# A change to a kernel

A Trainium2 kernel in raw Bass. Each change is traced through the code before it is run; then its result is given, and at the end why.

## The inputs

From the reference program:

~~~python
kernel_name = 'mk_adj_ffn_d1_adj_r2_2343b5'
~~~

The reference program's inputs, by name, type and shape:

~~~text
x: float32 [2048, 512]
adj: float32 [2048, 2048]
L0_gnn_W: float32 [8, 512, 64]
L0_gnn_a1: float32 [8, 64]
L0_gnn_a2: float32 [8, 64]
L0_gnn_W1: float32 [256, 512]
L0_gnn_b1: float32 [256]
L0_gnn_W2: float32 [128, 256]
L0_gnn_b2: float32 [128]
L0_gnn_W3: float32 [256, 128]
L0_gnn_b3: float32 [256]
L0_gnn_W4: float32 [512, 256]
L0_gnn_b4: float32 [512]
L0_ffn_gate_W: float32 [512, 8]
L0_ffn_gate_b: float32 [8]
L0_ffn_expert_W: float32 [8, 512, 512]
L0_ffn_expert_b: float32 [8, 512]
~~~

## The kernel

This version passes the check below. Parts that the changes do not touch are left out, as marked.

~~~python
from contextlib import ExitStack
import concourse.bass as bass
from concourse import mybir
ALU = mybir.AluOpType
ACT = mybir.ActivationFunctionType
AX = mybir.AxisListType
F32 = mybir.dt.float32
F32R = mybir.dt.float32r
BF16 = mybir.dt.bfloat16
RMAX = bass.bass_isa.ReduceOp.max
P = 128
N = 2048
F = 512
H = 8
D = 64
DX = D + 1
NT = N // P
KF = F // P
CH = 512
NC = N // CH
TC = CH // P
E = 8
# ... lines 23 to 25 left out
F1, F2, F3 = 256, 128, 256
ALPHA = 0.2
LN_EPS = 1e-5
# ... lines 29 to 40 stand in the diff
            return whole.enter_context(nc.semaphore(name))
        carried = sem("carried")
# ... lines 43 to 51 stand in the diff
        steep_d = sb(attention, "steep_d", [P, NT, H])
        s_rows3 = sb(attention, "s_rows3", [96, N], BF16)
        pick = sb(attention, "pick", [96, H + 1, P], BF16)
        adj_in = sb(attention, "adj_in", [P, 2, CH])
        rows = adj_bf[0:2 * H, 1].rearrange("p t i -> p (t i)").bitcast(F32)[:, 0:N]
        with ExitStack() as st:
            xs = sb(st, "xs", [P, NT, F])
            xt_hi = sb(st, "xt_hi", [P, 2, KF, CH], F32R)
            xt_lo = sb(st, "xt_lo", [P, 2, KF, CH], F32R)
# ... lines 61 to 87 left out
            with nc.Block() as block:
# ... lines 89 to 178 left out
                def _(pe):
                    pe.wait_ge(id_in, 16)
                    def turn(k):
                        for u in range(TC):
                            pe.wait_ge(xn_done, k * TC + u + 1)
                            for f in range(KF):
                                mm = pe.transpose(p_x[:, f, u * P:(u + 1) * P],
                                                  xn[:, u, f * P:(f + 1) * P], id_sb[:])
                                if u == TC - 1:
                                    mm.then_inc(xt_done, 1)
                    def products(k, b, first):
# ... lines 190 to 192 left out
                        for n, (l, r) in enumerate([(wa_hi, xt_hi), (wa_hi, xt_lo), (wa_lo, xt_hi)]):
                            for f in range(KF):
                                mm = pe.matmul(p_rows[:], l[:, f, :], r[:, b, f, :], start=(n + f == 0), stop=(n == 2 and f == KF - 1))
# ... lines 196 to 225 left out
            ones = sb(st, "ones", [P, P])
# ... lines 227 to 332 left out
        RB = 2
        HT = NG * TC
        with ExitStack() as st:
# ... lines 336 to 348 left out
            DXX = 2 * PARTS * DX
# ... lines 350 to 355 left out
            with nc.Block() as block:
# ... lines 357 to 391 left out
                def _(act):
                    act.sem_inc(relu_done, 2 * NG * JG)
                    def body(n, c, h, hb, cb):
                        act.wait_ge(s_ready, n + 1)
                        for g in range(NG):
                            act.wait_ge(m1_used, n * NG + g + 1)
                            act.wait_ge(m0_ready, n * NG + g + 1)
                            for j in range(JG):
                                t = g * JG + j
                                act.activation(m1[:, g, j, :], p_s[:, hb, :], ACT.Relu, scale=STEEP,
                                               bias=steep_d[:, t, bass.ds(h, 1)]).then_inc(relu_done, 1)
                    heads(act, body)
                @block.vector
                def _(dve):
# ... lines 406 to 413 left out
                    def body(n, c, h, hb, cb):
                        dve.wait_ge(conv_done, c * (NT // 2) + 1)
                        for g in range(NG):
                            edges = adj_bf[:, cb, g * JG:(g + 1) * JG, :]
                            dve.wait_ge(relu_done, (n * NG + g) * JG + (2 * NG + 1) * JG)
                            dve.tensor_tensor(m1[:, g], m1[:, g], edges, ALU.min).then_inc(m1_ready, 1)
                            dve.wait_ge(tiles_done, (n * NG + g) * TC + TC)
                            dve.wait_ge(m1_ready, n * NG + g + 1)
                            dve.tensor_tensor(m0[:, g % RB], edges, m1[:, g], ALU.subtract).then_inc(m0_ready, 1)
                            if g == 0:
                                evacuate(n, hb)
# ... lines 425 to 427 left out
                def _(pe):
# ... lines 429 to 434 left out
                    def body(n, c, h, hb, cb):
                        for g in range(NG):
                            if g == 1:
                                pe.wait_ge(relu_done, n * NG * JG + 2 * NG * JG)
                                pe.matmul(p_s[:, 1 - hb, :], pick[:, bass.ds(h + 1, 1), :].rearrange("p a c -> p (a c)"),
                                          s_rows3[:, bass.ds(c * CH, CH)], start=True, stop=True).then_inc(s_ready, 1)
                            pe.wait_ge(m1_ready, n * NG + g + 1)
                            for i in range(TC):
                                if g == 0:
                                    pe.wait_ge(acc_read, n * TC + i + 1)
                                for j in range(JG):
                                    mm = pe.matmul(p_acc[:, i, 0:DXX // 2], m1[:, g, j, i * P:(i + 1) * P],
                                                   uv[:, g * JG + j, bass.ds(h, 1), 0].rearrange("p a k d -> p (a k d)"),
                                                   start=(g == 0 and j == 0), stop=False, skip_group_check=True)
                            mm.then_inc(m1_used, 1)
                            pe.wait_ge(m0_ready, n * NG + g + 1 + NG)
                            for i in range(TC):
                                for j in range(JG):
                                    mm = pe.matmul(p_acc[:, i, DXX // 2:DXX], m0[:, g % RB, j, i * P:(i + 1) * P],
                                                   uv[:, g * JG + j, bass.ds(h, 1), 1].rearrange("p a k d -> p (a k d)"),
                                                   start=False, stop=(g == NG - 1 and j == JG - 1), skip_group_check=True)
                                mm.then_inc(tiles_done, 1)
                    heads(pe, body)
# ... lines 458 to 466 stand in the diff
            for name, src, k, m_ in layers:
                cut[name] = (sb(st, name + "_hi", [P, k // P, m_], F32R), sb(st, name + "_lo", [P, k // P, m_], F32R))
            b1_sb, b2_sb, b3_sb = sb(st, "b1_sb", [P, F1 // P]), sb(st, "b2_sb", [P, F2 // P]), sb(st, "b3_sb", [P, F3 // P])
            b4_sb = sb(st, "b4_sb", [P, F])
            h_sb = sb(st, "h_sb", [P, TC, F])
            e_sb = sb(st, "e_sb", [P, TC, F])
            et_hi = sb(st, "et_hi", [P, KF, CH], F32R)
            et_lo = sb(st, "et_lo", [P, KF, CH], F32R)
# ... lines 475 to 483 left out
            p_t = ps(st, "p_t", [P, KF, CH])
            p_m = ps(st, "p_m", [P, 4, CH])
# ... lines 486 to 491 left out
            xb_s, x2_s, stat_s, mean_s, var_s, rstd_s = (
                sem("xb_s"), sem("x2_s"), sem("stat_s"), sem("mean_s"), sem("var_s"), sem("rstd_s"))
            xn2_s, turned2, n_hi, n_lo, g_done, g_out = (
                sem("xn2_s"), sem("turned2"), sem("n_hi"), sem("n_lo"), sem("g_done"), sem("g_out"))
            raw, at = {}, 0
# ... lines 497 to 500 left out
            def spare(c):
                return num[:, c * TC:(c + 1) * TC].rearrange("p t h d -> p (t h d)")[:, 0:TC * F].rearrange("p (t f) -> p t f", f=F)
            def steps(stage_parts):
                for k in range(NC + 2):
                    for lag, part in stage_parts:
                        if 0 <= k - lag < NC:
                            part(k - lag)
            with nc.Block() as block:
                @block.sync
                def _(sp):
                    for i, (name, src, k, m_) in enumerate(layers):
                        sp.dma_start(raw[name], src.rearrange("(k p) m -> p k m", p=P)).then_inc(raw_in[i], 16)
# ... lines 513 to 521 stand in the diff
                    pool.memset(eps[:], LN_EPS).then_inc(half_s, 1)
                    pool.wait_ge(b_in, 64)
                    pool.wait_ge(half_s, 2)
                    def residual(c):
                        pool.wait_ge(xb_in[c], 16)
                        pool.tensor_tensor(spare(c), spare(c), b4_sb[:].unsqueeze(1).broadcast_to([P, TC, F]), ALU.add).then_inc(xb_s, 1)
                    def deviation(c):
                        pool.wait_ge(mean_s, TC * (c + 1))
                        pool.tensor_tensor(rstd[:], mv[:, :, 1], eps[:], ALU.add).then_inc(var_s, 1)
# ... lines 531 to 534 left out
                def _(dve):
                    for i, (name, src, k, m_) in enumerate(layers):
                        dve.wait_ge(raw_hi, i + 1)
                        dve.tensor_tensor(cut[name][1][:], raw[name], cut[name][0][:].bitcast(F32), ALU.subtract).then_inc(raw_lo, 1)
                    def heads_out(c):
# ... lines 540 to 544 left out
                        dve.tensor_tensor(h_sb[:].rearrange("p t (h d) -> p t h d", h=H), mine[:, :, :, 0:D],
                                          rden[:].unsqueeze(3).broadcast_to([P, TC, H, D]), ALU.mult).then_inc(h_step, 1)
                        dve.wait_ge(h_step, c * 5 + 2)
                        dve.tensor_scalar(e_sb[:], h_sb[:], 0.0, None, ALU.min).then_inc(h_step, 1)
                    def elu(c):
                        dve.wait_ge(exp_s, c + 1)
                        dve.scalar_tensor_tensor(h_sb[:], h_sb[:], 0.0, e_sb[:], ALU.max, ALU.add).then_inc(h_step, 1)
                        dve.wait_ge(h_step, c * 5 + 4)
                        dve.tensor_scalar(h_sb[:], h_sb[:], -1.0, None, ALU.add).then_inc(h_step, 1)
                    def enc_lo(c):
                        for f in range(KF):
                            dve.wait_ge(e_hi, c * KF + f + 1)
                            dve.tensor_tensor(et_lo[:, f, :], p_t[:, f, :], et_hi[:, f, :].bitcast(F32), ALU.subtract).then_inc(e_lo, 1)
                    def hidden_lo(c, first, slots):
                        for n, slot in enumerate(slots, first):
                            dve.wait_ge(y_act, c * 10 + 2 * n + 2)
                            dve.tensor_tensor(y_lo[:, slot, :], y_f[:, slot, :], y_hi[:, slot, :].bitcast(F32), ALU.subtract).then_inc(y_cut, 1)
                    def layer_out(c):
# ... lines 563 to 569 stand in the diff
                        for i in range(TC):
                            dve.wait_ge(stat_s, c * TC + i + 1)
                            dve.bn_aggr(mv[:, i, :], stats[:, i, :]).then_inc(mean_s, 1)
                    def norm(c):
                        dve.wait_ge(rstd_s, c + 1)
                        for i in range(TC):
                            dve.tensor_scalar(spare(c)[:, i, :], x2[:, c * TC + i, :], mv[:, i, 0:1], rstd[:, i:i + 1],
                                              ALU.subtract, ALU.mult).then_inc(xn2_s, 1)
# ... lines 578 to 586 stand in the diff
                def _(act):
                    for i, (name, src, k, m_) in enumerate(layers):
                        act.wait_ge(raw_in[i], 16)
                        act.activation(cut[name][0][:], raw[name], ACT.Copy).then_inc(raw_hi, 1)
# ... lines 591 to 594 left out
                    def enc_hi(c):
                        for f in range(KF):
                            act.wait_ge(turned, c * KF + f + 1)
                            act.activation(et_hi[:, f, :], p_t[:, f, :], ACT.Copy).then_inc(e_hi, 1)
                    hidden = [(0, b1_sb[:, 0:1], 0), (1, b1_sb[:, 1:2], 1), (2, b2_sb[:, 0:1], 0),
                              (0, b3_sb[:, 0:1], 0), (1, b3_sb[:, 1:2], 1)]
                    def relu(c, which):
                        for n in which:
                            bank, bias, slot = hidden[n]
                            act.wait_ge(mm_done, c * 9 + (5 if n == 3 else n + 1))
                            act.activation(y_f[:, slot, :], p_m[:, bank, :], ACT.Relu, bias=bias).then_inc(y_act, 1)
                            act.activation(y_hi[:, slot, :], p_m[:, bank, :], ACT.Relu, bias=bias).then_inc(y_act, 1)
# ... lines 607 to 619 stand in the diff
                    def product(dst, name, o, k, hi, lo):
                        w_h, w_l = cut[name]
                        for n, (l, r) in enumerate([(w_h, hi), (w_l, hi), (w_h, lo)]):
                            for f in range(k):
                                mm = pe.matmul(dst, l[:, f, o * P:(o + 1) * P], r[:, f, :], start=(n + f == 0), stop=(n == 2 and f == k - 1))
                        return mm
                    def turn(src, done):
                        for f in range(KF):
                            for i in range(TC):
                                mm = pe.transpose(p_t[:, f, i * P:(i + 1) * P], src[:, i, f * P:(f + 1) * P], id_sb[:])
                            mm.then_inc(done, 1)
                    def turn_enc(c):
                        pe.wait_ge(h_step, c * 5 + 5)
                        if c >= 2:
                            pe.wait_ge(n_lo, (c - 1) * KF)
                        turn(h_sb, turned)
# ... lines 636 to 646 stand in the diff
                        for o in range(F3 // P):
                            product(p_m[:, o, :], "w3", o, 1, y_hi, y_lo).then_inc(mm_done, 1)
                    def layer4(c):
                        pe.wait_ge(y_cut, c * 5 + 5)
                        if c:
                            pe.wait_ge(g_out, c)
                        w_h, w_l = cut["w4"]
# ... lines 654 to 660 stand in the diff
                        pe.wait_ge(xn2_s, (c + 1) * TC)
                        if c + 1 < NC:
                            pe.wait_ge(e_lo, (c + 2) * KF)
                        turn(spare(c), turned2)
                    def gate(c):
# ... lines 666 to 733 stand in the diff
                    def step(ins):
# ... lines 735 to 813 stand in the diff
    head_pick = np.zeros((96, H + 1, P), np.float32)
# ... lines 815 to 820 stand in the diff
        "w": np.asarray(L0_gnn_W).transpose(1, 0, 2).reshape(F, H * D),
        "a1": np.asarray(L0_gnn_a1).reshape(-1), "a2": np.asarray(L0_gnn_a2).reshape(-1),
        "w1": np.asarray(L0_gnn_W1).T, "b1": np.asarray(L0_gnn_b1).reshape(-1, P).T,
        "w2": np.asarray(L0_gnn_W2).T, "b2": np.asarray(L0_gnn_b2).reshape(-1, P).T,
        "w3": np.asarray(L0_gnn_W3).T, "b3": np.asarray(L0_gnn_b3).reshape(-1, P).T,
        "w4": np.asarray(L0_gnn_W4).T, "b4": np.asarray(L0_gnn_b4),
        "gate_w": np.asarray(L0_ffn_gate_W), "gate_b": np.asarray(L0_ffn_gate_b),
        "expert_w": np.asarray(L0_ffn_expert_W), "expert_b": np.asarray(L0_ffn_expert_b),
# ... lines 829 to 834 stand in the diff
    for name, a in arrays.items():
        a = np.ascontiguousarray(a)
        feeds["in_" + name] = a
        aps.append(nc.dram_tensor("in_" + name, a.shape, mybir.dt.from_np(a.dtype), kind="ExternalInput").ap())
# ... lines 839 to 842 left out
~~~

## The check

Each version is built for the chip and then run in the instruction-level simulator with its race detector on. The run must end, and the outputs must be finite and agree with the reference within bounds. A version can fail by a data race, a semaphore race, a deadlock, NaN or inf, wrong values, a read of memory that it has not written, or a refusal by the build. The simulator fills memory that was never written with NaN and refuses most reads of bytes that still belong to an earlier tile. The race detector takes semaphore waits and drains, with what follows from them, as order. Queue order serves between TensorE's matmuls and transposes, except in the row-tile case below; on another engine it does not order a compute instruction's write after an earlier compute instruction's read, whatever the distance. It also counts as data races, when nothing orders them, two engines on one PSUM bank and 32-partition quadrant, reads included; two matmuls from different row tiles of one tiling mode into one bank and quadrant; and two Pool instructions in which different Q7 cores both read or both write the same 16 partitions, the cores being counted from each operand's start partition. A wait on an engine's compute instruction covers its earlier compute instructions. Most reads of SBUF or PSUM bytes last written under another tensor's name are refused, padding included.

## Change 1, to the kernel above

~~~diff
--- before.py
+++ after.py
@@ -29,12 +29,14 @@
 GATE_EPS = 1e-4
 W_THRES = 0.1
 TOPK = 2
+NS = (TOPK * N + E * (P - 1)) // P
+XR = 3
 STEEP = float(2 ** 64)
 def layer_kernel(nc, x, adj_t, w, a1, a2, w1, b1, w2, b2, w3, b3, w4, b4,
-                 gate_w, gate_b, expert_w, expert_b, ident, head_pick, before, out):
+                 gate_w, gate_b, expert_w, expert_b, ident, head_pick, before, route, prefix, out):
     with ExitStack() as whole:
-        def sb(stack, name, shape, dt=F32):
-            return stack.enter_context(nc.sbuf_tensor(name, shape, dt))
+        def sb(stack, name, shape, dt=F32, side=None):
+            return stack.enter_context(nc.sbuf_tensor(name, shape, dt, side=side))
         def ps(stack, name, shape, dt=F32):
             return stack.enter_context(nc.psum_tensor(name, shape, dt))
         def sem(name):
@@ -43,9 +45,12 @@
         id_sb = sb(whole, "id_sb", [P, P])
         x_tiles = x.rearrange("(t p) f -> p t f", p=P)
         out_tiles = out.rearrange("(t p) f -> p t f", p=P)
+        xn2_d = nc.dram_tensor("xn2_d", (N, F), F32).ap()
+        y_d = nc.dram_tensor("y_d", (NS * P, F), F32).ap()
         adj_tiles = adj_t.rearrange("(t p) i -> p t i", p=P)
-        num = sb(whole, "num", [P, NT, H, DX])
-        colsum = sb(whole, "colsum", [P, H, DX])
+        sums_kept = ExitStack()
+        num = sb(sums_kept, "num", [P, NT, H, DX], side="right")
+        colsum = sb(sums_kept, "colsum", [P, H, DX], side="right")
         attention = ExitStack()
         scale = sb(attention, "scale", [P, NT, H, 2])
         adj_bf = sb(attention, "adj_bf", [P, 2, NT, CH], BF16)
@@ -458,9 +463,14 @@
         attention.close()
         late = ExitStack()
         x2 = sb(late, "x2", [P, NT, F])
-        x2t_hi = sb(late, "x2t_hi", [P, KF, N], F32R)
-        x2t_lo = sb(late, "x2t_lo", [P, KF, N], F32R)
-        sc = sb(late, "sc", [P, NT, E])
+        scores = sb(late, "scores", [P, NT, E])
+        route_sb = sb(late, "route_sb", [P, P + NS + 1 + NT + 1])
+        prefix_sb = sb(late, "prefix_sb", [P, 2, P], BF16)
+        gb_sb = sb(late, "gb_sb", [P, E])
+        tri = sb(late, "tri", [P, E * E])
+        raw_kept = ExitStack()
+        ew_raw = sb(raw_kept, "ew_raw", [P, E, KF, F])
+        ew_in, small_in, xn2_out = sem("ew_in"), sem("small_in"), sem("xn2_out")
         with ExitStack() as st:
             layers = [("w1", w1, F, F1), ("w2", w2, F1, F2), ("w3", w3, F2, F3), ("w4", w4, F3, F), ("gate", gate_w, F, E)]
             cut = {}
@@ -513,9 +523,18 @@
                     for dst, src in ((b1_sb, b1), (b2_sb, b2), (b3_sb, b3)):
                         sp.dma_start(dst[:], src).then_inc(b_in, 16)
                     sp.dma_start(b4_sb[:], b4.partition_broadcast(P)).then_inc(b_in, 16)
-                    for c in range(NC):
+                    for dst, src in ((gb_sb[:], gate_b.partition_broadcast(P)), (tri[:], before.partition_broadcast(P)),
+                                     (route_sb[:], route), (prefix_sb[:].rearrange("p a c -> p (a c)"), prefix)):
+                        sp.dma_start(dst, src).then_inc(small_in, 16)
+                    def load(c):
                         sp.wait_ge(h_step, c * 5 + 2)
                         sp.dma_start(spare(c), x_tiles[:, c * TC:(c + 1) * TC, :]).then_inc(xb_in[c], 16)
+                        for e in range(c * E // NC, (c + 1) * E // NC):
+                            sp.dma_start(ew_raw[:, e], expert_w[e].rearrange("(k p) f -> p k f", p=P)).then_inc(ew_in, 16)
+                    def store_norm(c):
+                        sp.wait_ge(xn2_s, (c + 1) * TC)
+                        sp.dma_start(xn2_d.rearrange("(t p) f -> p t f", p=P)[:, c * TC:(c + 1) * TC, :], spare(c)).then_inc(xn2_out, 16)
+                    steps([(0, load), (2, store_norm)])
                 @block.gpsimd
                 def _(pool):
                     pool.memset(half[:], -0.5).then_inc(half_s, 1)
@@ -563,7 +582,7 @@
                         dve.wait_ge(xb_s, c + 1)
                         for i in range(TC):
                             dve.wait_ge(mm_done, c * 9 + 6 + i)
-                            dve.tensor_tensor(x2[:, c * TC + i, :], p_m[:, (2 + i) % 4, :], spare(c)[:, i, :], ALU.add).then_inc(x2_s, 1)
+                            dve.tensor_tensor(x2[:, c * TC + i, :], p_m[:, i, :], spare(c)[:, i, :], ALU.add).then_inc(x2_s, 1)
                         for i in range(TC):
                             dve.wait_ge(x2_s, c * TC + i + 1)
                             dve.bn_stats(stats[:, i, :], x2[:, c * TC + i, :]).then_inc(stat_s, 1)
@@ -578,9 +597,8 @@
                     def norm_lo(c):
                         for f in range(KF):
                             dve.wait_ge(n_hi, c * KF + f + 1)
-                            here = (slice(None), f, slice(c * CH, (c + 1) * CH))
-                            dve.tensor_tensor(x2t_lo[here], p_t[:, f, :], x2t_hi[here].bitcast(F32), ALU.subtract).then_inc(n_lo, 1)
-                    steps([(2, norm), (0, heads_out), (1, lambda c: hidden_lo(c, 0, (0, 1))), (2, norm_lo),
+                            dve.tensor_tensor(et_lo[:, f, :], p_t[:, f, :], et_hi[:, f, :].bitcast(F32), ALU.subtract).then_inc(n_lo, 1)
+                    steps([(0, heads_out), (2, norm), (1, lambda c: hidden_lo(c, 0, (0, 1))), (2, norm_lo),
                            (1, lambda c: hidden_lo(c, 2, (0,))), (0, elu), (1, lambda c: hidden_lo(c, 3, (0, 1))),
                            (0, enc_lo), (1, layer_out)])
                 @block.scalar
@@ -607,13 +625,13 @@
                     def norm_hi(c):
                         for f in range(KF):
                             act.wait_ge(turned2, c * KF + f + 1)
-                            act.activation(x2t_hi[:, f, c * CH:(c + 1) * CH], p_t[:, f, :], ACT.Copy).then_inc(n_hi, 1)
-                    def scores(c):
+                            act.activation(et_hi[:, f, :], p_t[:, f, :], ACT.Copy).then_inc(n_hi, 1)
+                    def scores_out(c):
                         act.wait_ge(g_done, c + 1)
-                        act.activation(sc[:, c * TC:(c + 1) * TC, :], p_m[:, 3, 0:TC * E].rearrange("p (t e) -> p t e", e=E),
+                        act.activation(scores[:, c * TC:(c + 1) * TC, :], p_m[:, 3, 0:TC * E].rearrange("p (t e) -> p t e", e=E),
                                        ACT.Copy).then_inc(g_out, 1)
                     steps([(0, exp), (1, lambda c: relu(c, (0, 1))), (2, norm_hi), (1, lambda c: relu(c, (2,))),
-                           (2, scores), (1, lambda c: relu(c, (3, 4))), (0, enc_hi)])
+                           (2, scores_out), (1, lambda c: relu(c, (3, 4))), (0, enc_hi)])
                 @block.tensor
                 def _(pe):
                     pe.wait_ge(raw_lo, len(layers))
@@ -636,11 +654,13 @@
                     def layer1(c):
                         pe.wait_ge(e_lo, (c + 1) * KF)
                         if c:
-                            pe.wait_ge(x2_s, c * TC)
+                            pe.wait_ge(x2_s, c * TC - 2)
                         for o in range(F1 // P):
                             product(p_m[:, o, :], "w1", o, KF, et_hi, et_lo).then_inc(mm_done, 1)
                     def layer2(c):
                         pe.wait_ge(y_cut, c * 5 + 2)
+                        if c:
+                            pe.wait_ge(x2_s, c * TC)
                         product(p_m[:, 2, :], "w2", 0, 2, y_hi, y_lo).then_inc(mm_done, 1)
                     def layer3(c):
                         pe.wait_ge(y_cut, c * 5 + 3)
@@ -654,7 +674,7 @@
                         for i in range(TC):
                             for n, (l, r) in enumerate([(y_hi, w_h), (y_hi, w_l), (y_lo, w_h)]):
                                 for f in range(2):
-                                    mm = pe.matmul(p_m[:, (2 + i) % 4, :], l[:, f, i * P:(i + 1) * P], r[:, f, :],
+                                    mm = pe.matmul(p_m[:, i, :], l[:, f, i * P:(i + 1) * P], r[:, f, :],
                                                    start=(n + f == 0), stop=(n == 2 and f == 1))
                             mm.then_inc(mm_done, 1)
                     def turn_norm(c):
@@ -666,68 +686,125 @@
                         pe.wait_ge(n_lo, (c + 1) * KF)
                         w_h, w_l = cut["gate"]
                         for i in range(TC):
-                            at = slice((c * TC + i) * P, (c * TC + i + 1) * P)
-                            for n, (l, r) in enumerate([(x2t_hi, w_h), (x2t_hi, w_l), (x2t_lo, w_h)]):
+                            for n, (l, r) in enumerate([(et_hi, w_h), (et_hi, w_l), (et_lo, w_h)]):
                                 for f in range(KF):
-                                    mm = pe.matmul(p_m[:, 3, i * E:(i + 1) * E], l[:, f, at], r[:, f, :],
+                                    mm = pe.matmul(p_m[:, 3, i * E:(i + 1) * E], l[:, f, i * P:(i + 1) * P], r[:, f, :],
                                                    start=(n + f == 0), stop=(n == 2 and f == KF - 1))
                         mm.then_inc(g_done, 1)
                     steps([(1, layer1), (2, turn_norm), (1, layer2), (2, gate), (1, layer3), (0, turn_enc), (1, layer4)])
+        sums_kept.close()
+        raw_kept.close()
         with ExitStack() as st:
-            raw_w = sb(st, "raw_w", [P, 2, KF, F])
-            ew_hi = sb(st, "ew_hi", [P, 2, KF, F], F32R)
-            ew_lo = sb(st, "ew_lo", [P, 2, KF, F], F32R)
-            gb_sb = sb(st, "gb_sb", [P, E])
-            tri = sb(st, "tri", [P, E * E])
-            eb_sb = sb(st, "eb_sb", [E, F])
-            gt = sb(st, "gt", [P, NT, E, E])
-            eq = sb(st, "eq", [P, NT, E, E])
-            rank = sb(st, "rank", [P, NT, E])
+            ew_lo = sb(st, "ew_lo", [P, E, KF, F], F32R)
+            ew_hi = sb(st, "ew_hi", [P, E, KF, F], F32R)
+            xt_hi = sb(st, "xt_hi2", [P, XR, F], F32R)
+            xt_lo = sb(st, "xt_lo2", [P, XR, F], F32R)
+            ring = sb(st, "ring", [P, 2 * XR, F])
+            eb_bc = sb(st, "eb_bc", [P, E, F])
+            sel = sb(st, "sel", [P, NT, E])
+            sel_bf = sb(st, "sel_bf", [P, NT + 1, E], BF16)
+            pr = sb(st, "pr", [P, NT, E])
             col = sb(st, "col", [P, 4, NT])
-            pr = sb(st, "pr", [P, NT, E])
-            comb_t = num[:].rearrange("p t h d -> p (t h d)")[0:E, 0:N]
-            p_y = ps(st, "p_y", [P, 4, F])
-            p_c = ps(st, "p_c", [E, 3, CH])
-            ew_in = [sem("ew_in0"), sem("ew_in1")]
-            small_in, ewhi_s, ewlo_s, sc_step, ex2_s = (
-                sem("small_in"), sem("ewhi_s"), sem("ewlo_s"), sem("sc_step"), sem("ex2_s"))
-            ct_done, ct_out, y_done, y_read, out_s = sem("ct_done"), sem("ct_out"), sem("y_done"), sem("y_read"), sem("out_s")
-            RING = 4
+            ahead = sb(st, "ahead", [P, NT + 1, E])
+            pos_e = sb(st, "pos_e", [P, NT, E])
+            base = sb(st, "base", [P, 2, E])
+            pos = sb(st, "pos", [P, 2, NT])
+            tile_no = sb(st, "tile_no", [P, 2 * NT])
+            wts = sb(st, "wts", [P, 2, NT])
+            pos_u = sb(st, "pos_u", [P, 2, NT], mybir.dt.uint32)
+            ids = sb(st, "ids", [P, NS], mybir.dt.uint32)
+            slot_e = sb(st, "slot_e", [P, NS], mybir.dt.int32)
+            p_t = ps(st, "p_t2", [P, XR, F])
+            p_y = ps(st, "p_y", [P, XR, F])
+            p_r = ps(st, "p_r", [P, F])
+            xg, y_ring = ring[:, 0:XR, :], ring[:, XR:2 * XR, :]
+            work = ring[:].rearrange("p r f -> p (r f)")
+            EE = NT * E * E
+            gt = work[:, 0:EE].rearrange("p (t e f) -> p t e f", t=NT, e=E)
+            eq = work[:, EE:2 * EE].rearrange("p (t e f) -> p t e f", t=NT, e=E)
+            ge = work[:, 0:2 * NT * (NS + 1)].rearrange("p (t s) -> p t s", t=2 * NT)
+            cmp = work[:, 2 * NT * (NS + 1):][:, 0:NS * E]
+            cmp_n = cmp[:, 0:E * NT].rearrange("p (e k) -> p e k", e=E)
+            cmp_e = cmp[:, 0:E * E].rearrange("p (e f) -> p e f", e=E)
+            cmp_s = cmp.rearrange("p (s e) -> p s e", e=E)
+            QW = 2 * NT * NS
+            one_q = work[:, 2 * XR * F - QW:].bitcast(BF16).rearrange("p (t a s) -> p t a s", t=2 * NT, a=2)
+            one_r = eb_bc[:, E // 2:, :].rearrange("p e f -> p (e f)").bitcast(BF16).rearrange("p (t r) -> p t r", t=2 * NT)
+            back = eb_bc
+            iota_r = route_sb[:, 0:P]
+            bound = route_sb[:, P:P + NS + 1]
+            tile_t = route_sb[:, P + NS + 1:P + NS + 1 + NT]
+            own_p = route_sb[:, P + NS + 1 + NT:P + NS + 2 + NT]
+            eb_in, sc_step, ex2_s, ewhi_s, ewlo_s = sem("eb_in"), sem("sc_step"), sem("ex2_s"), sem("ewhi_s"), sem("ewlo_s")
+            prefix_done, node_done, q_scaled, ids_done = sem("prefix_done"), sem("node_done"), sem("q_scaled"), sem("ids_done")
+            xg_in = [sem(f"xg_in{r}") for r in range(XR)]
+            turned3, xthi_s, xtlo_s, y_done, y_s = sem("turned3"), sem("xthi_s"), sem("xtlo_s"), sem("y_done"), sem("y_s")
+            y_out = [sem(f"y_out{r}") for r in range(XR)]
+            GB = E
+            back_in = [sem(f"back_in{i}") for i in range(GB)]
+            mixed, out_s = sem("mixed"), sem("out_s")
+            AT_SEL, AT_PR, AT_Q, AT_R = 9, 11, 26, 29
+            DVE_CUTS = (2, 5, 7)
+            def slot_tiles(eng, body):
+                with eng.Fori(0, NS // XR - 1) as k:
+                    for r in range(XR):
+                        body(k * XR + r, k, r, False)
+                for r in range(XR):
+                    body(NS - XR + r, NS // XR - 1, r, r == XR - 1)
             with nc.Block() as block:
                 @block.sync
                 def _(sp):
-                    for dst, src in ((gb_sb[:], gate_b.partition_broadcast(P)), (tri[:], before.partition_broadcast(P)), (eb_sb[:], expert_b)):
-                        sp.dma_start(dst, src).then_inc(small_in, 16)
-                    ew = expert_w.rearrange("e (k p) f -> e p k f", p=P)
-                    with sp.Fori(0, E // 2) as ee:
-                        for b in range(2):
-                            sp.wait_ge(ewlo_s, ee * 2 + b + 1)
-                            sp.dma_start(raw_w[:, b], ew[bass.ds(ee * 2 + b, 1)].rearrange("e p k f -> p (e k) f")).then_inc(ew_in[b], 16)
+                    for e in range(E):
+                        if e == E // 2:
+                            sp.wait_ge(node_done, 1)
+                        sp.dma_start(eb_bc[:, e, :], expert_b[e].partition_broadcast(P)).then_inc(eb_in, 16)
+                    def body(s, k, r, last):
+                        sp.wait_ge(y_s, s + 1 + XR)
+                        sp.dma_start(y_d.rearrange("(s p) f -> s p f", p=P)[bass.ds(s, 1)].rearrange("a p f -> p (a f)"),
+                                     y_ring[:, r, :]).then_inc(y_out[r], 16)
+                    slot_tiles(sp, body)
                     for t in range(NT):
-                        sp.wait_ge(y_read, RING + (E) * NT + t + 1)
+                        sp.wait_ge(mixed, 2 * t + 2)
                         sp.dma_start(out_tiles[:, t, :], x2[:, t, :]).then_inc(out_s, 16)
                     sp.wait_ge(out_s, 16 * NT)
                 @block.gpsimd
                 def _(pool):
-                    pool.sem_inc(ewlo_s, 2)
-                    with pool.Fori(0, E // 2) as ee:
-                        for b in range(2):
-                            pool.wait_ge(ewhi_s, ee * 2 + b + 1)
-                            pool.tensor_tensor(ew_lo[:, b], raw_w[:, b], ew_hi[:, b].bitcast(F32), ALU.subtract).then_inc(ewlo_s, 1)
+                    for e in range(E):
+                        if e not in DVE_CUTS:
+                            pool.wait_ge(ewhi_s, e + 1)
+                            pool.tensor_tensor(ew_lo[:, e], ew_raw[:, e], ew_hi[:, e].bitcast(F32), ALU.subtract).then_inc(ewlo_s, 1)
+                    pool.wait_ge(xn2_out, 16 * NC)
+                    pool.wait_ge(ids_done, 1)
+                    for s in range(NS):
+                        if s >= XR:
+                            pool.wait_ge(turned3, s - XR + 1)
+                        pool.indirect_dma_start(xg[:, s % XR, :], None, xn2_d,
+                                                bass.IndirectOffsetOnAxis(ap=ids[:, s:s + 1], axis=0)).then_inc(xg_in[s % XR], 16)
+                    for r in range(XR):
+                        pool.wait_ge(y_out[r], 16 * (NS // XR + 1))
+                    for i in range(2 * NT):
+                        if i >= GB:
+                            pool.wait_ge(mixed, i - GB + 1)
+                        pool.indirect_dma_start(back[:, i % GB, :], None, y_d,
+                                                bass.IndirectOffsetOnAxis(ap=pos_u[:, i % 2, i // 2:i // 2 + 1], axis=0)).then_inc(back_in[i % GB], 16)
                 @block.scalar
                 def _(act):
-                    def cut_hi(ee, b):
-                        act.wait_ge(ew_in[b], 16 * (ee + 1))
-                        act.wait_ge(y_done, ee * 2 * NT + b * NT + 2 * NT)
-                        act.activation(ew_hi[:, b], raw_w[:, b], ACT.Copy).then_inc(ewhi_s, 1)
-                    act.sem_inc(y_done, 3 * NT)
-                    for b in range(2):
-                        cut_hi(0, b)
-                    act.wait_ge(sc_step, 7)
+                    act.wait_ge(ew_in, 16 * E)
+                    def cut_hi(e):
+                        act.activation(ew_hi[:, e], ew_raw[:, e], ACT.Copy).then_inc(ewhi_s, 1)
+                    for e in range(3):
+                        cut_hi(e)
+                    act.wait_ge(sc_step, AT_PR)
                     act.activation(pr[:], pr[:], ACT.Exp).then_inc(ex2_s, 1)
-                    with act.Fori(1, E // 2) as ee:
-                        for b in range(2):
-                            cut_hi(ee, b)
+                    for e in range(3, E):
+                        cut_hi(e)
+                    act.wait_ge(small_in, 64)
+                    act.wait_ge(sc_step, AT_Q)
+                    act.activation(one_q[:, :, 0, :], ge[:, :, 0:NS], ACT.Copy, scale=own_p).then_inc(q_scaled, 1)
+                    def body(s, k, r, last):
+                        act.wait_ge(turned3, s + 1)
+                        act.activation(xt_hi[:, r, :], p_t[:, r, :], ACT.Copy).then_inc(xthi_s, 1)
+                    slot_tiles(act, body)
                 @block.vector
                 def _(dve):
                     steps = [0]
@@ -735,79 +812,144 @@
                         steps[0] += 1
                         ins.then_inc(sc_step, 1)
                         dve.wait_ge(sc_step, steps[0])
-                    dve.wait_ge(small_in, 48)
-                    step(dve.tensor_tensor(sc[:], sc[:], gb_sb[:].unsqueeze(1).broadcast_to([P, NT, E]), ALU.add))
-                    step(dve.tensor_scalar(sc[:], sc[:], GATE_EPS, None, ALU.max))
-                    other = sc[:].unsqueeze(2).broadcast_to([P, NT, E, E])
-                    own = sc[:].unsqueeze(3).broadcast_to([P, NT, E, E])
-                    step(dve.tensor_tensor(gt[:], other, own, ALU.is_gt))
-                    step(dve.tensor_tensor(eq[:], other, own, ALU.is_equal))
-                    ones_before = tri[:].rearrange("p (e f) -> p e f", e=E).unsqueeze(1).broadcast_to([P, NT, E, E])
-                    step(dve.tensor_tensor(eq[:], eq[:], ones_before, ALU.mult))
-                    step(dve.tensor_reduce(col[:, 0, :], sc[:], AX.X, ALU.max))
-                    step(dve.tensor_tensor(pr[:], sc[:], col[:, 0, :].unsqueeze(2).broadcast_to([P, NT, E]), ALU.subtract))
-                    step(dve.tensor_tensor(gt[:], gt[:], eq[:], ALU.add))
-                    step(dve.tensor_reduce(rank[:], gt[:], AX.X, ALU.add))
-                    step(dve.tensor_scalar(rank[:], rank[:], float(TOPK), None, ALU.is_lt))
+                    def cut_lo(e):
+                        dve.wait_ge(ewhi_s, e + 1)
+                        dve.tensor_tensor(ew_lo[:, e], ew_raw[:, e], ew_hi[:, e].bitcast(F32), ALU.subtract).then_inc(ewlo_s, 1)
+                    for r in range(XR):
+                        dve.sem_inc(y_out[r], 16)
+                    dve.sem_inc(y_s, XR)
+                    dve.wait_ge(small_in, 64)
+                    step(dve.tensor_tensor(scores[:], scores[:], gb_sb[:].unsqueeze(1).broadcast_to([P, NT, E]), ALU.add))
+                    step(dve.tensor_scalar(scores[:], scores[:], GATE_EPS, None, ALU.max))
+                    other = scores[:].unsqueeze(2).broadcast_to([P, NT, E, E])
+                    own = scores[:].unsqueeze(3).broadcast_to([P, NT, E, E])
+                    step(dve.tensor_tensor(eq, other, own, ALU.is_equal))
+                    tri_e = tri[:].rearrange("p (e f) -> p e f", e=E)
+                    step(dve.tensor_tensor(eq, eq, tri_e.unsqueeze(1).broadcast_to([P, NT, E, E]), ALU.mult))
+                    step(dve.tensor_tensor(gt, other, own, ALU.is_gt))
+                    step(dve.tensor_tensor(gt, gt, eq, ALU.add))
+                    step(dve.tensor_reduce(sel[:], gt, AX.X, ALU.add))
+                    step(dve.tensor_scalar(sel[:], sel[:], float(TOPK), None, ALU.is_lt))
+                    dve.memset(sel_bf[:, NT, :], 0.0)
+                    step(dve.tensor_copy(sel_bf[:, 0:NT, :], sel[:]))
+                    assert steps[0] == AT_SEL
+                    step(dve.tensor_reduce(col[:, 0, :], scores[:], AX.X, ALU.max))
+                    step(dve.tensor_tensor(pr[:], scores[:], col[:, 0, :].unsqueeze(2).broadcast_to([P, NT, E]), ALU.subtract))
+                    assert steps[0] == AT_PR
+                    dve.wait_ge(prefix_done, 1)
+                    step(dve.tensor_copy(ahead[:], p_r[:, 0:(NT + 1) * E].rearrange("p (t e) -> p t e", e=E)))
+                    step(dve.tensor_tensor(cmp_n, ahead[:, NT, :].unsqueeze(2).broadcast_to([P, E, NT]),
+                                           bound[:, 0:NT].unsqueeze(1).broadcast_to([P, E, NT]), ALU.is_gt))
+                    step(dve.tensor_reduce(base[:, 0, :], cmp_n, AX.X, ALU.add))
+                    step(dve.tensor_tensor(cmp_e, tri_e, base[:, 0:1, :].broadcast_to([P, E, E]), ALU.mult))
+                    step(dve.tensor_reduce(base[:, 0, :], cmp_e, AX.X, ALU.add))
+                    step(dve.tensor_scalar(base[:, 1, :], base[:, 0, :], float(P), None, ALU.mult))
+                    step(dve.tensor_tensor(pos_e[:], ahead[:, 0:NT, :], base[:, 1:2, :].broadcast_to([P, NT, E]), ALU.add))
+                    step(dve.tensor_tensor(pos_e[:], pos_e[:], sel[:], ALU.mult))
+                    step(dve.tensor_reduce(pos[:, 1, :], pos_e[:], AX.X, ALU.max))
+                    step(dve.tensor_reduce(pos[:, 0, :], pos_e[:], AX.X, ALU.add))
+                    step(dve.tensor_tensor(pos[:, 0, :], pos[:, 0, :], pos[:, 1, :], ALU.subtract))
+                    by_node = pos[:].rearrange("p a t -> p (a t)")
+                    step(dve.tensor_tensor(ge, by_node.unsqueeze(2).broadcast_to([P, 2 * NT, NS + 1]),
+                                           bound.unsqueeze(1).broadcast_to([P, 2 * NT, NS + 1]), ALU.is_ge))
+                    step(dve.tensor_reduce(tile_no[:], ge, AX.X, ALU.add))
+                    step(dve.scalar_tensor_tensor(tile_no[:], tile_no[:], -float(P), by_node, ALU.mult, ALU.add))
+                    step(dve.tensor_tensor(ge[:, :, 0:NS], ge[:, :, 0:NS], ge[:, :, 1:NS + 1], ALU.subtract))
+                    assert steps[0] == AT_Q
+                    for a in range(2):
+                        at = slice(a * NT, (a + 1) * NT)
+                        step(dve.tensor_tensor(one_q[:, at, 1, :], ge[:, at, 0:NS], tile_t.unsqueeze(2).broadcast_to([P, NT, NS]), ALU.mult))
+                    step(dve.tensor_tensor(one_r, iota_r.unsqueeze(1).broadcast_to([P, 2 * NT, P]),
+                                           tile_no[:].unsqueeze(2).broadcast_to([P, 2 * NT, P]), ALU.is_equal))
+                    assert steps[0] == AT_R
+                    step(dve.tensor_tensor(cmp_s, base[:, 1:2, :].broadcast_to([P, NS, E]), bound[:, 0:NS].unsqueeze(2).broadcast_to([P, NS, E]), ALU.is_le))
+                    step(dve.tensor_reduce(cmp_s[:, :, 0], cmp_s, AX.X, ALU.add))
+                    step(dve.tensor_scalar(slot_e[:], cmp_s[:, :, 0], -1.0, None, ALU.add))
+                    dve.wait_ge(node_done, 1)
+                    step(dve.tensor_copy(ahead[:].rearrange("p t e -> p (t e)")[:, 0:2 * NS], p_r[:, 256:256 + 2 * NS]))
+                    by_slot = ahead[:].rearrange("p t e -> p (t e)")[:, 0:2 * NS].rearrange("p (a s) -> p a s", a=2)
+                    dve.scalar_tensor_tensor(ids[:], by_slot[:, 1, :], float(P), by_slot[:, 0, :], ALU.mult, ALU.add).then_inc(ids_done, 1)
+                    for e in DVE_CUTS:
+                        cut_lo(e)
                     dve.wait_ge(ex2_s, 1)
                     step(dve.tensor_reduce(col[:, 1, :], pr[:], AX.X, ALU.add))
                     step(dve.reciprocal(col[:, 1, :], col[:, 1, :]))
                     step(dve.tensor_tensor(pr[:], pr[:], col[:, 1, :].unsqueeze(2).broadcast_to([P, NT, E]), ALU.mult))
-                    step(dve.scalar_tensor_tensor(pr[:], pr[:], W_THRES, rank[:], ALU.max, ALU.mult))
+                    step(dve.scalar_tensor_tensor(pr[:], pr[:], W_THRES, sel[:], ALU.max, ALU.mult))
                     step(dve.tensor_reduce(col[:, 2, :], pr[:], AX.X, ALU.add))
                     step(dve.tensor_scalar(col[:, 2, :], col[:, 2, :], float(TOPK), None, ALU.mult))
                     step(dve.reciprocal(col[:, 3, :], col[:, 2, :]))
                     step(dve.tensor_tensor(pr[:], pr[:], col[:, 3, :].unsqueeze(2).broadcast_to([P, NT, E]), ALU.mult))
-                    def expert(e, first):
-                        for t in range(NT):
-                            dve.wait_ge(y_done, e * NT + t + 1 + 3 * NT)
-                            if not first:
-                                dve.wait_ge(y_read, (e - 1) * NT + t + 1 + RING)
-                            dve.scalar_tensor_tensor(x2[:, t, :], p_y[:, t % RING, :], pr[:, t, bass.ds(e, 1)], x2[:, t, :],
-                                                     ALU.mult, ALU.add).then_inc(y_read, 1)
-                    dve.sem_inc(y_read, RING)
-                    expert(0, True)
-                    for t4 in range(NC):
-                        dve.wait_ge(ct_done, t4 + 1)
-                        dve.tensor_copy(comb_t[:, t4 * CH:(t4 + 1) * CH], p_c[:, t4 % 3, :]).then_inc(ct_out, 1)
-                    with dve.Fori(1, E) as e:
-                        expert(e, False)
+                    step(dve.tensor_tensor(pos_e[:], pos_e[:], pos[:, 1, :].unsqueeze(2).broadcast_to([P, NT, E]), ALU.is_equal))
+                    step(dve.tensor_tensor(pos_e[:], pr[:], pos_e[:], ALU.mult))
+                    step(dve.tensor_tensor(pr[:], pr[:], pos_e[:], ALU.subtract))
+                    step(dve.tensor_reduce(wts[:, 1, :], pos_e[:], AX.X, ALU.add))
+                    step(dve.tensor_reduce(wts[:, 0, :], pr[:], AX.X, ALU.add))
+                    step(dve.tensor_copy(pos_u[:], pos[:]))
+                    dve.wait_ge(eb_in, 16 * E)
+                    def lo(s, r):
+                        dve.wait_ge(xthi_s, s + 1)
+                        dve.tensor_tensor(xt_lo[:, r, :], p_t[:, r, :], xt_hi[:, r, :].bitcast(F32), ALU.subtract).then_inc(xtlo_s, 1)
+                    def body(s, k, r, last):
+                        if not last:
+                            lo(s + 1, (r + 1) % XR)
+                        dve.wait_ge(y_done, s + 1)
+                        dve.wait_ge(y_out[r], k * 16 + 16)
+                        e = dve.value_load(slot_e[0:1, bass.ds(s, 1)], min_val=0, max_val=E - 1)
+                        dve.tensor_tensor(y_ring[:, r, :], p_y[:, r, :], eb_bc[:, bass.ds(e, 1), :].rearrange("p a f -> p (a f)"),
+                                          ALU.add).then_inc(y_s, 1)
+                    lo(0, 0)
+                    slot_tiles(dve, body)
                     for t in range(NT):
-                        dve.wait_ge(y_done, E * NT + t + 1 + 3 * NT)
-                        dve.wait_ge(y_read, (E - 1) * NT + t + 1 + RING)
-                        dve.tensor_tensor(x2[:, t, :], p_y[:, t % RING, :], x2[:, t, :], ALU.add).then_inc(y_read, 1)
+                        for a in range(2):
+                            i = 2 * t + a
+                            dve.wait_ge(back_in[i % GB], 16 * (i // GB + 1))
+                            if a:
+                                dve.wait_ge(mixed, i)
+                            dve.scalar_tensor_tensor(x2[:, t, :], back[:, i % GB, :], wts[:, a, t:t + 1], x2[:, t, :],
+                                                     ALU.mult, ALU.add).then_inc(mixed, 1)
                 @block.tensor
                 def _(pe):
-                    def expert(e, b):
-                        pe.wait_ge(ewlo_s, e + 3)
-                        for t in range(NT):
-                            pe.wait_ge(y_read, e * NT + t + 1)
-                            for f in range(KF):
-                                hi, lo = x2t_hi[:, f, t * P:(t + 1) * P], x2t_lo[:, f, t * P:(t + 1) * P]
-                                pe.matmul(p_y[:, t % RING, :], hi, ew_hi[:, b, f, :], start=(f == 0), stop=False)
-                                pe.matmul(p_y[:, t % RING, :], hi, ew_lo[:, b, f, :], start=False, stop=False)
-                                mm = pe.matmul(p_y[:, t % RING, :], lo, ew_hi[:, b, f, :], start=False, stop=(f == KF - 1))
-                            mm.then_inc(y_done, 1)
-                    expert(0, 0)
-                    pe.wait_ge(sc_step, 18)
+                    pe.wait_ge(small_in, 64)
+                    pe.wait_ge(sc_step, AT_SEL)
+                    counts = p_r[:, 0:(NT + 1) * E].rearrange("p (t e) -> p t e", e=E)
+                    pe.matmul(counts, prefix_sb[:, 0, :], sel_bf[:], start=True, stop=False, skip_group_check=True)
                     for t in range(NT):
-                        if t == 3 * TC:
-                            pe.wait_ge(ct_out, 1)
-                        mm = pe.transpose(p_c[:, t // TC % 3, t % TC * P:(t % TC + 1) * P], pr[:, t, :], id_sb[:])
-                        if t % TC == TC - 1:
-                            mm.then_inc(ct_done, 1)
-                    expert(1, 1)
-                    with pe.Fori(1, E // 2) as ee:
-                        for b in range(2):
-                            expert(ee * 2 + b, b)
-                    pe.wait_ge(ct_out, NC)
-                    for t in range(NT):
-                        pe.wait_ge(y_read, E * NT + t + 1)
-                        pe.matmul(p_y[:, t % RING, :], comb_t[:, t * P:(t + 1) * P], eb_sb[:], start=True, stop=True).then_inc(y_done, 1)
+                        mm = pe.matmul(counts[:, t + 1:, :], prefix_sb[:, 1, :], sel_bf[:, t:t + 1, :].broadcast_to([P, NT - t, E]),
+                                       start=False, stop=(t == NT - 1), skip_group_check=True)
+                    mm.then_inc(prefix_done, 1)
+                    pe.wait_ge(q_scaled, 1)
+                    pe.wait_ge(sc_step, AT_R)
+                    for i in range(2 * NT):
+                        mm = pe.matmul(p_r[:, 256:256 + 2 * NS], one_r[:, i, :], one_q[:, i].rearrange("p a s -> p (a s)"),
+                                       start=(i == 0), stop=(i == 2 * NT - 1))
+                    mm.then_inc(node_done, 1)
+                    def turn(k, r):
+                        pe.wait_ge(xg_in[r], k * 16 + 16)
+                        for f in range(KF):
+                            mm = pe.transpose(p_t[:, r, f * P:(f + 1) * P], xg[:, r, f * P:(f + 1) * P], id_sb[:])
+                        mm.then_inc(turned3, 1)
+                    def body(s, k, r, last):
+                        if not last:
+                            turn(k + (r + 1) // XR, (r + 1) % XR)
+                        e = pe.value_load(slot_e[0:1, bass.ds(s, 1)], min_val=0, max_val=E - 1)
+                        pe.wait_ge(xtlo_s, s + 1)
+                        pe.wait_ge(y_s, s + 1)
+                        for f in range(KF):
+                            hi, lo = xt_hi[:, r, f * P:(f + 1) * P], xt_lo[:, r, f * P:(f + 1) * P]
+                            w_h, w_l = (w_[:, bass.ds(e, 1), f, :].rearrange("p a f -> p (a f)") for w_ in (ew_hi, ew_lo))
+                            pe.matmul(p_y[:, r, :], hi, w_h, start=(f == 0), stop=False)
+                            pe.matmul(p_y[:, r, :], hi, w_l, start=False, stop=False)
+                            mm = pe.matmul(p_y[:, r, :], lo, w_h, start=False, stop=(f == KF - 1))
+                        mm.then_inc(y_done, 1)
+                    turn(0, 0)
+                    pe.wait_ge(ewlo_s, E)
+                    slot_tiles(pe, body)
         late.close()
     return nc
 def kernel(x, adj, L0_gnn_W, L0_gnn_a1, L0_gnn_a2, L0_gnn_W1, L0_gnn_b1, L0_gnn_W2, L0_gnn_b2, L0_gnn_W3, L0_gnn_b3,
            L0_gnn_W4, L0_gnn_b4, L0_ffn_gate_W, L0_ffn_gate_b, L0_ffn_expert_W, L0_ffn_expert_b):
+    import ml_dtypes
     import numpy as np
     from concourse import bacc
     from concourse.bass_utils import run_bass_kernel_spmd
@@ -815,6 +957,10 @@
     for k in range(3):
         for h in range(H + 1):
             head_pick[32 * k + h, h] = 1.0
+    by_p = lambda row: np.broadcast_to(row.astype(np.float32), (P, row.size))
+    route = np.concatenate([by_p(np.arange(P) - P), by_p(P * np.arange(NS + 1)), by_p(np.arange(NT)),
+                            np.arange(P, dtype=np.float32)[:, None]], axis=1)
+    prefix = np.concatenate([np.triu(np.ones((P, P)), 1), np.ones((P, P))], axis=1).astype(ml_dtypes.bfloat16)
     arrays = {
         "x": np.asarray(x),
         "adj_t": np.asarray(adj).T,
@@ -829,6 +975,7 @@
         "ident": np.eye(P, dtype=np.float32),
         "head_pick": head_pick.reshape(96, (H + 1) * P),
         "before": np.tril(np.ones((E, E), np.float32), -1).reshape(-1),
+        "route": route, "prefix": prefix,
     }
     nc = bacc.Bacc("TRN2", target_bir_lowering=False, num_devices=1)
     feeds, aps = {}, []
~~~

### Trace

1. Hunks in order.
   - Constants: NS = (4096+1016)//128 = 39, XR = 3.
   - `num` and `colsum` move to `side="right"` on `sums_kept`. DRAM `xn2_d` and `y_d` are new.
   - `late` drops x2t and gains `scores`, `route_sb`, `prefix_sb`, `gb_sb`, `tri`. `ew_raw` sits on `raw_kept`.
   - SP of the encoder block: small loads, `load` with expert weights, and `store_norm` (`xn2_out`).
   - `x2` now reads p_m bank i. The norm path reuses `et_hi`/`et_lo`. `heads_out` runs before `norm`. The layer1 and layer2 waits change.
   - `sums_kept` and `raw_kept` close before the last block, which is rewritten as routing, gather, 39 slot tiles and a gather back.
   - Host: `route`, `prefix`.

2. p_m banks. Layer4 writes banks 0 to 3. `layer1(c)` waits x2_s >= 4c-2: for c=1 that is 2, so banks 0 and 1 are read. `layer2` waits 4c, so banks 2 and 3 are read. `gate(c)` on bank 3 follows layer2(c+1). At c=3 it follows `xn2_s >= 16`, after all x2 adds. Layer4 waits `g_out >= c`. Closed.

3. Shared `et_hi`: PE issues layer1(k-1), turn_norm(k-2), gate(k-2), turn_enc(k). `norm_hi` writes after turned2, which covers layer1's reads. `enc_hi` writes after turned, which covers gate's reads. Closed. The DVE reorder adds no visible cycle; the waits inside lines 540 to 544 are left out.

4. DVE step counts: the copy into `sel_bf` is 9, the subtraction into `pr` 11, the difference of `ge` 26, `one_r` 29. All match the AT constants. The `sel_bf` memset precedes step 9 and is covered by it.

5. Routing values. `prefix[:,0]` is triu(1), so row m sums k<m. Tile t adds totals to columns t+1 to 16, NT-t of them. `tile_no` = -128(tile+1)+pos = row-128, which matches `iota_r` = p-128. Empty slots give id 0, a legal row. 13 groups of 3 give 39 tiles. bf16 holds 0 to 127 exactly. Closed.

6. Views in `work` (3072 words): ge 0..1280, cmp 1280..1592, one_q 1824..3072; gt and eq end at 2048 and are dead before one_q. Gathers into words 0..1536 wait `ids_done`, which follows node_done. one_r occupies eb_bc experts 4 to 7, whose loads wait node_done. Closed.

7. Slot pipeline at s=3, r=0. The gather waits turned3 >= 1. ACT overwrites xt_hi[0] after turned3 >= 4, and turn(3) is issued in body 2, after the matmuls of tile 0. PE waits y_s >= 4, meaning tile 0 was read from p_y[0]. DVE waits y_out[0] >= 32. SP for s=0 waits y_s >= 4. For the last tile, s=38, k=12, y_out[2] >= 208. Pool then waits 224 = 16+13*16. Both value_loads follow ids_done through xg_in or DVE's own waits. No cycle.

8. `ewlo_s` gets five increments from Pool and three from DVE; PE waits for 8, so all are needed. ACT reaches q_scaled without needing a later DVE step. No deadlock.

9. `ew_raw` after close: the first tensor of the new stack is `ew_lo`, same shape and start, so ew_lo[e] replaces ew_raw[e] in place. ACT reads ew_raw[e] before ewhi_s e+1, and each cutter waits for it. The weight DMAs are covered by `act.wait_ge(ew_in, 16 * E)`. Every ew_raw read precedes the write of that slice under the new name. Closed.

10. Space in the last block, in bytes: id 512, x2 32768, scores 512, route 740, prefix 512, gb 32, tri 256 come to 35332. ew_lo and ew_hi 131072 give 166404. xt pair 12288 gives 178692. ring 12288 gives 190980. eb_bc 16384 gives 207364. sel to pos_e add 2608, and base to slot_e 888, for 210860. The limit is about 208 KiB, so it fits by about 2,000 before alignment. PSUM uses 3+3+1 = 7 banks.

11. Who still uses the bytes on the right? `num` is 33280 B and `colsum` 2080 B. 210860+35360 = 246220 exceeds 212992 and even 229376, so the new tensors must cover part of old `num`. With 212992 as the top, num starts at 179712. spare(0) is 179712..187904, spare(1) 188032..196224, spare(2) 196352..204544, spare(3) 204672..212864. ring is 178692..190980, eb_bc 190980..207364, and sel onward lies in spare(3).

12. The last accesses of num in the encoder block include `sp.dma_start(xn2_d...[:, c * TC:(c + 1) * TC, :], spare(c)).then_inc(xn2_out, 16)`. Which wait orders the end of that read? SP's function ends with `steps([(0, load), (2, store_norm)])` and no wait on xn2_out. The name is new, so unchanged left-out lines cannot wait on it. The only wait is `pool.wait_ge(xn2_out, 16 * NC)` in the last block, after Pool's cuts and before its gathers.

13. Writers that do not pass that wait: SP at once issues `sp.dma_start(eb_bc[:, e, :], ...)` for e=0..3, bytes 190980..199172, over spare(1) and spare(2). DVE waits only small_in >= 64, then writes `eq` at 182788..186884 over spare(0), and `sel` and `sel_bf` over spare(3). None is ordered after the four stores' reads.

14. Could the block boundary close it? It can bring the engines together, but the end of SP's DMA has to be learned from a semaphore. The Trainium skill's DMA page says that the ordering a kernel author has is the completion semaphore, and that DMAs on one queue are not ordered by it. A drain of SP's instructions says nothing of a transfer already handed over. If the top were 229376, spare(0) would be 196096..204288, still under eb_bc, so the overlap does not hang on placement.

15. Remaining places: `back` reuses eb_bc only after all y_out waits. `mixed` orders a=0 before a=1 and before the output store. Both close.

16. Arithmetic, banks and counts hold. The fault is the reuse of `num` while the xn2 stores may still be reading it. It is met at the start of the last block, before any wrong value could reach a gather. The remaining doubt is whether the block's end counts as completion of SP's transfers. The forecast is a data race.

Verdict before the run: it fails with a data race (chance of passing: 29 in 100).

### Result

The version failed with a data race.

~~~text
RaceCondition: Single-core race (core 0)
WRITE(sel) without proper synchronization with prior op READ(num) that updates xn2_out to 64, but this WRITE only waited on xn2_out >= 16. The prior op is SDMA packets on HWDGE queue of SP (qSPDynamicHW) engines 0,1,2,3,4,5,6,7,8,9,10,11,12,13,14,15 (#72 on engine 0).
Prior Instruction I-3994 :  SP DMACopy wait:S[xn2_s]>=16 out=[dt.float32@xn2_d_set+786432:[[512, 128], [65536, 4], [1, 512]]] in=[dt.float32@num_set+6240:[[8320, 128], [512, 4], [1, 512]]] queue=qSPDynamicHW mode=Copy oob_is_err=True cce_op=AluOpType.bypass single_packet=False ant_dge_precooked=True  update:S[xn2_out]+=16
Current Instruction I-5514 : DVE TensorReduce wait:S[sc_step]>=6 out=[dt.float32@sel_set:[[128, 128], [1, 128]]] in=[dt.float32@ring_set:[[3072, 128], [8, 128], [1, 8]]] op=AluOpType.add axis=AxisListType.X  update:S[sc_step]++1
~~~

## Trying a fix

Step 13 found it: DVE's `sel` write lands in `spare(3)` (offset 6240) while the fourth store, taking `xn2_out` to 64, may still read `num`; only 16 is ordered. Every engine needs 64, so SP must wait before the block ends, covering `eq` and `eb_bc` too.

~~~diff
--- before.py
+++ after.py
@@ -536,4 +536,5 @@
                         sp.dma_start(xn2_d.rearrange("(t p) f -> p t f", p=P)[:, c * TC:(c + 1) * TC, :], spare(c)).then_inc(xn2_out, 16)
                     steps([(0, load), (2, store_norm)])
+                    sp.wait_ge(xn2_out, 16 * NC)
                 @block.gpsimd
                 def _(pool):
~~~

Four stores give 4 * 16 = 64, and SP waits for all of it after issuing them, so the block boundary hands the end of every read of `num` to all engines. The stores depend only on `xn2_s`, so no cycle appears. `scores` already passes from ACT to DVE across that boundary. The remaining risk is a second fault in the rewritten last block, such as the reuse of `ew_raw` under `ew_lo`, which the trace closes. Chance of passing: 80 in 100.

The patched version stopped with an error in the simulator.

~~~text
RuntimeError: an output partially overlaps an input of the same instruction, and the engine reads and writes as it goes rather than reading the whole input first, so it would read bytes it has already written. Use disjoint tensors, an exact alias, or a layout whose writes trail its reads.
~~~

### A second try, on top of the first

The first fault is gone: no race is named now, and another that it hid shows. The message names no instruction. Likeliest is DVE's step 26, which writes `ge[:, :, 0:NS]` while its second input is `ge[:, :, 1:NS + 1]`, the same words moved by one. The same slip stands in the reduce of `cmp_s` into its own `cmp_s[:, :, 0]`. Change 1 brought in both lines. `ew_lo[:, e]` over `ew_raw[:, e]` is an exact alias by step 9. A repair must supply disjoint outputs. The difference needs 32 * 39 = 1248 words, and `xt_lo` holds 1536, idle until the slot tiles; it is written as F32R, and 0 and 1 stay exact. The 39 sums fit in `ahead`, whose counts are already used up.

~~~diff
--- before.py
+++ after.py
@@ -725,4 +725,8 @@
             eq = work[:, EE:2 * EE].rearrange("p (t e f) -> p t e f", t=NT, e=E)
             ge = work[:, 0:2 * NT * (NS + 1)].rearrange("p (t s) -> p t s", t=2 * NT)
+            hit_flat = xt_lo[:].rearrange("p r f -> p (r f)")[:, 0:2 * NT * NS]
+            hit_out = hit_flat.rearrange("p (t s) -> p t s", t=2 * NT)
+            hit = hit_flat.bitcast(F32).rearrange("p (t s) -> p t s", t=2 * NT)
+            slot_sum = ahead[:].rearrange("p t e -> p (t e)")[:, 0:NS]
             cmp = work[:, 2 * NT * (NS + 1):][:, 0:NS * E]
             cmp_n = cmp[:, 0:E * NT].rearrange("p (e k) -> p e k", e=E)
@@ -802,5 +806,5 @@
                     act.wait_ge(small_in, 64)
                     act.wait_ge(sc_step, AT_Q)
-                    act.activation(one_q[:, :, 0, :], ge[:, :, 0:NS], ACT.Copy, scale=own_p).then_inc(q_scaled, 1)
+                    act.activation(one_q[:, :, 0, :], hit, ACT.Copy, scale=own_p).then_inc(q_scaled, 1)
                     def body(s, k, r, last):
                         act.wait_ge(turned3, s + 1)
@@ -856,15 +860,15 @@
                     step(dve.tensor_reduce(tile_no[:], ge, AX.X, ALU.add))
                     step(dve.scalar_tensor_tensor(tile_no[:], tile_no[:], -float(P), by_node, ALU.mult, ALU.add))
-                    step(dve.tensor_tensor(ge[:, :, 0:NS], ge[:, :, 0:NS], ge[:, :, 1:NS + 1], ALU.subtract))
+                    step(dve.tensor_tensor(hit_out, ge[:, :, 0:NS], ge[:, :, 1:NS + 1], ALU.subtract))
                     assert steps[0] == AT_Q
                     for a in range(2):
                         at = slice(a * NT, (a + 1) * NT)
-                        step(dve.tensor_tensor(one_q[:, at, 1, :], ge[:, at, 0:NS], tile_t.unsqueeze(2).broadcast_to([P, NT, NS]), ALU.mult))
+                        step(dve.tensor_tensor(one_q[:, at, 1, :], hit[:, at, :], tile_t.unsqueeze(2).broadcast_to([P, NT, NS]), ALU.mult))
                     step(dve.tensor_tensor(one_r, iota_r.unsqueeze(1).broadcast_to([P, 2 * NT, P]),
                                            tile_no[:].unsqueeze(2).broadcast_to([P, 2 * NT, P]), ALU.is_equal))
                     assert steps[0] == AT_R
                     step(dve.tensor_tensor(cmp_s, base[:, 1:2, :].broadcast_to([P, NS, E]), bound[:, 0:NS].unsqueeze(2).broadcast_to([P, NS, E]), ALU.is_le))
-                    step(dve.tensor_reduce(cmp_s[:, :, 0], cmp_s, AX.X, ALU.add))
-                    step(dve.tensor_scalar(slot_e[:], cmp_s[:, :, 0], -1.0, None, ALU.add))
+                    step(dve.tensor_reduce(slot_sum, cmp_s, AX.X, ALU.add))
+                    step(dve.tensor_scalar(slot_e[:], slot_sum, -1.0, None, ALU.add))
                     dve.wait_ge(node_done, 1)
                     step(dve.tensor_copy(ahead[:].rearrange("p t e -> p (t e)")[:, 0:2 * NS], p_r[:, 256:256 + 2 * NS]))
~~~

Both outputs are now disjoint from their inputs, and no step count changes. ACT reads `hit` before `q_scaled`; PE waits for that and raises `node_done`, which DVE awaits before it can write `xt_lo` again. `ahead` is rewritten only after `slot_e`. No space is added. The risks are that the message meant the cuts of `ew_raw`, should the two starts differ, or that the slot tiles, not known to have run yet, hide another fault. Chance of passing: 66 in 100.

The patched version passed the check.

The last run confirms that the two patches together pass; the patched version was not run on a chip. It does not tell which of the two overlaps stopped the simulator, as both were mended at once. SP's wait cures the race with more order than needed: "Every engine needs 64" is false, since DVE and SP's loads are the first to write old `num`. It gives up the overlap of the stores with the next block. "A repair must supply disjoint outputs" is false too: the message also accepts an exact alias or writes that trail the reads.

## Why change 1 failed

The rule is in the Trainium skill's DMA page: a transfer is finished only at its full completion count. Before the change `num` was kept for the whole kernel and no store to `xn2_d` read it. In the failing version Pool alone waits for the full count in the last block.

The credited 16 is likely inherited: `load(3)` follows `store_norm(0)` on SP's queue, and Pool waits for `xb_in[3]`. No printed line gives DVE more. A chip could store routing data into `xn2_d` in place of normalised rows; that was not run.

The second fault's rule is the simulator's: an output that partially overlaps an input is refused unless its writes trail the reads. By address they do trail in both lines, since each word is read before it is written, so the refusal of either shows no wrong value. Separate outputs meet the rule without that argument; as far as the printed lines show, the second patch only quiets the check.

The trace in hindsight. The forecast was right, by the true cause; steps 11 to 14 decided it. The recounted sums hold: 210860, 179712, and 204672..212864 for `spare(3)`. The first result settles step 16's doubt: a block's end does not finish SP's transfers.

Step 13 is likely false in "None is ordered after the four stores' reads", if that is taken of each writer and the stores that read its bytes. The message credits the first store, so `eq` over `spare(0)` was probably ordered. Its `eb_bc` loads share SP's queue with the stores, and within one ring a later write comes after an earlier read; only packets on different engines are unordered. No message named those loads, and the patched version orders them in any case.

Step 4 counted the difference of `ge`, and no step looked at the overlapping operands there or in the reduce of `cmp_s`, so step 16's "Arithmetic, banks and counts hold" missed the later refusal. Step 3 left lines 540 to 544 open.

To carry over. When a buffer is freed and its bytes reused in a later block, list the DMAs that may still read or write it and check that every engine or queue writing there first is ordered after their full completion count, not only the engine that uses the DMA's result. Within one ring, a later DMA write already comes after an earlier read. Check each in-place instruction as well: its output should be disjoint from its inputs or an exact alias.
